# A change to a kernel

A Trainium2 kernel in Tile. Each change is traced through the code before it is run; then its result is given, and at the end why.

## The inputs

From the reference program:

~~~python
kernel_name = 'mk_sandwich_d1_jaxref_r4_75e187'
~~~

The reference program's inputs, by name, type and shape:

~~~text
L0_attn_hidden_states: float32 [8, 512, 1024]
L0_attn_Wq: float32 [1024, 1024]
L0_attn_Wk: float32 [1024, 1024]
L0_attn_Wv: float32 [1024, 1024]
L0_attn_Wo: float32 [1024, 1024]
L0_ffn_weight: float32 [1024, 1024]
L0_ffn_bias: float32 [1024]
L0_ffn_lora_A: float32 [3, 16, 1024]
L0_ffn_lora_B: float32 [3, 1024, 16]
L0_ffn_lora_start_indices: int32 [4]
~~~

## The kernel

This version passes the check below. Parts that the changes do not touch are left out, as marked.

~~~python
from collections import defaultdict
from contextlib import ExitStack
import concourse.bass as bass
import concourse.tile as tile
from concourse import mybir
from concourse.bass import ts
from concourse.masks import make_identity
from concourse._compat import with_exitstack
F32 = mybir.dt.float32
I32 = mybir.dt.int32
AF = mybir.ActivationFunctionType
ALU = mybir.AluOpType
PSUM = bass.MemoryType.PSUM
DRAM = bass.MemoryType.DRAM
P = 128
B, S, E = 8, 512, 1024
HEADS, HD = 16, 64
NT = S // P
NK = E // P
NH = NK // 2
HT = S // 2
NG = 2
HALF = 512
NLORA, RANK = 3, 16
NR = NLORA * RANK
EPS = 1e-5
MASK_VAL = -1e9
ALL = slice(None)
PRODUCTS = [
# ... lines 30 to 37 left out
NP = len(PRODUCTS)
GROUPS = {
# ... lines 40 to 47 left out
ORDER = ["P1", "P2", "P4", "P5", "P7", "P6", "P3"]
LAST = ["P1", "P6", "P5", "P7", "P2", "P4", "P3"]
SUB = 256
SUBS = {
# ... lines 52 to 59 left out
SLOTS = ["P6", "P1", "P3", "P5", "P4", "P7", "P2"]
QK = {"P1": "A", "P2": "B", "P6": "D", "P7": "E", "P4": "F", "P5": "D", "P3": "E"}
ACCS = {"a": 1, "b": 2, "c": 2, "d": 1}
SLOT_L = {"L11": 0, "L12": 1, "S3": 2, "L22": 3, "S1": 4, "S2": 5, "S4": 6}
SLOT_R = {"R11": 0, "R21": 1, "T3": 2, "R22": 3, "T1": 4, "T2": 5, "T4": 6}
SUM_R = ((4, 2, 0), (5, 3, 4), (6, 1, 5), (2, 3, 2))
SUM_L = ((4, 2, 3, ALU.add), (5, 4, 0, ALU.subtract), (2, 0, 2, ALU.subtract), (6, 1, 5, ALU.subtract))
LORA = {
    "P2": (0, (0, 1, 6)), "P3": (0, (2, 3, 7)), "P7": (1, (2, 3, 7)), "P4": (1, (4, 5, 8)),
}
LORA_SUB = {"P2": (0, 0), "P3": (0, 1), "P7": (1, 1), "P4": (1, 2)}
class Product:
    def __init__(self, nc, pool, tmp, shape, name, mm, dest):
        self.nc, self.pool, self.tmp, self.shape, self.name = nc, pool, tmp, shape, name
        self.mm, self.dest = mm, dest
        self.acc, self.t = {}, {}
    def product(self, n):
        a = PRODUCTS[n][2]
        first = a not in self.acc
        if first:
            self.acc[a] = self.pool.tile(self.shape, F32, tag="acc", name=f"acc{a}_{self.name}")
        self.mm(self.acc[a], n, first)
    def _tmp(self, n):
        self.t[n] = self.tmp.tile(self.shape, F32, tag=n, name=f"{n}_{self.name}")
        return self.t[n]
    def drain(self, n):
        nc, t, acc = self.nc, self.t, self.acc
        add = lambda out, x, a: nc.vector.tensor_tensor(out, acc[a], x, op=ALU.add)
        if n == 1:
            nc.scalar.copy(self._tmp("p1"), acc["a"])
        elif n == 2:
            add(self._tmp("u2"), t["p1"], "b")
        elif n == 4:
            add(t["p1"], t["p1"], "b")
            add(self.dest(1, 1), t["p1"], "c")
        elif n == 5:
            nc.scalar.copy(self.dest(0, 0), acc["a"])
        elif n == 6:
            add(self.dest(1, 0), t["p1"], "d")
        elif n == 7:
            add(self.dest(0, 1), t["u2"], "c")
@with_exitstack
def sandwich_kernel(
# ... lines 103 to 116 left out
):
    nc = tc.nc
    ctx.enter_context(tc.manual_schedule())
    const = ctx.enter_context(tc.tile_pool(name="const", bufs=1))
    dram = ctx.enter_context(tc.tile_pool(name="dram", bufs=1, space=DRAM))
    ident = const.tile([P, P], F32, name="ident")
    make_identity(nc, ident)
    eps = const.tile([P, 1], F32, name="eps")
    nc.gpsimd.memset(eps, EPS)
    eps_sd = const.tile([P, 1], F32, name="eps_sd")
    attn = [dram.tile([P, NG, 2, 7, 2, P], F32, name=f"attn_{b}") for b in range(B)]
    x1d = [dram.tile([P, NT, E], F32, name=f"x1_{b}") for b in range(B)]
    x1t = [dram.tile([P, NT, NK, P], F32, name=f"x1t_{b}") for b in range(B)]
    htd = [dram.tile([P, S], F32, name=f"ht_{b}") for b in range(B)]
    vd = [dram.tile([P, NT, E], F32, name=f"vd_{b}") for b in range(B)]
    xop = [dram.tile([P, 49, 2, 2, P], F32, name=f"xop_{n}") for n in range(B // 2)]
    wqk_d = [dram.tile([P, 49, 2, 2, P], F32, name=f"wqk_{g}") for g in range(NG)]
    w2_d = {n: dram.tile([P, 8, 49, 64], F32, name=f"{n}_d") for n in ("wo", "wf")}
    events = defaultdict(list)
    def run(tick, filler):
        evs = events.pop(tick, [])
        got = []
        for e in evs:
            if isinstance(e, tuple) and e[0] == "pe":
                got.append(e[1]())
        if filler:
            filler()
        got = iter(got)
        for e in evs:
            if not isinstance(e, tuple):
                e()
            elif e[0] == "post":
                e[1](next(got))
    def at(tick, fn, kind=None):
        events[tick].append((kind, fn) if kind else fn)
    def run_rest():
        for k in sorted(events):
            run(k, None)
        assert not events, sorted(events)
    N2 = len(GROUPS) * NP
    env = {}
    LW = {"wv": {}, "wo": {}, "wf": {}}
    RX = {}
    C = {}
    hts = {}
    role = {n: i for i, n in enumerate(("R11", "R21", "R12", "R22", "T1", "T2", "T4"))}
    def load_left(pool, src, n, tag):
        i, j = int(n[1]) - 1, int(n[2]) - 1
        t = LW["wv"]["S3" if n == "L21" else n] = pool.tile([P, 7, 2, SUB], F32, tag=tag, name=f"wv_{n}")
        nc.sync.dma_start(out=t[:, 0:4], in_=src[i, j])
    def sub_left(n, step, eng):
        t = LW["wv"][n]
        out, x, y, op = SUM_L[step]
        eng.tensor_tensor(t[:, out], t[:, x], t[:, y], op=op)
    def sum_left(pool, n, part, eng):
        W = LW["wv"]
        x, y, op = {
            "S1": ("S3", "L22", ALU.add), "S3": ("L11", "S3", ALU.subtract),
            "S2": ("S1", "L11", ALU.subtract), "S4": ("L12", "S2", ALU.subtract),
        }[n]
        c = slice(2 * part, min(2 * part + 2, 7))
        if n not in W:
            W[n] = pool.tile([P, 7, 2, SUB], F32, tag=n, name=f"wv_{n}")
        eng.tensor_tensor(W[n][:, c], W[x][:, c], W[y][:, c], op=op)
    def load_sums(pool, name, n, tag, queue=nc.sync):
        t = LW[name][n] = pool.tile([P, 8, 7, 64], F32, tag=tag, name=f"{name}_{n}")
        queue.dma_start(out=t, in_=w2_d[name][:, :, 7 * SLOT_L[n] : 7 * SLOT_L[n] + 7])
    def open_right(pool, q, n):
        RX[q, n] = pool.tile([P, 7, 2, P], F32, tag=f"g{role[n]}", name=f"{n}_{q}")
    def load_right(pool, q, n):
        g, h = int(n[1]) - 1, int(n[2]) - 1
        open_right(pool, q, n)
        if q < B:
            nc.sync.dma_start(out=RX[q, n], in_=attn[q][:, g, h])
            return
        src = x1t[q - B]
        nc.sync.dma_start(
            out=RX[q, n][:, 0:4].rearrange("p (t k) c n -> p t (k c n)", t=2),
            in_=src[:, 2 * h : 2 * h + 2, ts(g, NH), :].rearrange("p t k n -> p t (k n)"),
        )
    def sub_right(q, n, eng):
        t = RX[q, n]
        for out, x, y in SUM_R:
            eng.tensor_tensor(t[:, out], t[:, x], t[:, y], op=ALU.subtract)
    def sum_right(pool, q, n, eng, part=slice(0, 3)):
        x, y = {"T1": ("R12", "R11"), "T2": ("R22", "T1"), "T4": ("R21", "T2"), "T3": ("R22", "R12")}[n]
        if (q, n) in RX:
            pass
        elif n == "T3":
            RX[q, n] = RX[q, "R12"]
        else:
            open_right(pool, q, n)
        for c in (slice(0, 2), slice(2, 4), slice(4, 7))[part]:
            eng.tensor_tensor(RX[q, n][:, c], RX[q, x][:, c], RX[q, y][:, c], op=ALU.subtract)
    def next_roles():
        old = dict(role)
        for new, was in (("R11", "R11"), ("R21", "R21"), ("R12", "T4"), ("R22", "T1"),
                         ("T1", "R12"), ("T2", "T2"), ("T4", "R22")):
            role[new] = old[was]
    def open_c(q, tag):
        first = q >= 0 and (tag == "A" or tag in ("c11", "c21") and q % 2 == 0)
        two = q >= 0 and tag in ("c12", "c22")
        C[q, tag] = env["cl" if first else "cp"].tile(
            [P, 2, HALF], F32, tag=tag, bufs=1 + two, name=f"{tag}_{q}"
        )
    class Group:
        def __init__(self, q, g):
            self.q, self.name = q, f"{q}_{g}"
            self.L, self.R, self.tag = GROUPS[g]
            self.W = LW["wv" if q < 0 else "wo" if q < B else "wf"]
            self.lora = LORA.get(g) if q >= B else None
            self.acc, self.t, self.opened = {}, {}, False
        def product(self, p):
            l, r, a = SUBS[p]
            first = a not in self.acc
            if first:
                self.acc[a] = env["acc"].tile(
# ... lines 234 to 237 left out
            for k in range(2):
# ... lines 239 to 242 left out
                nc.tensor.matmul(
                    acc, lhsT=right[:, SLOT_R[r], k, :], rhs=moving,
                    start=(first and k == 0), stop=True, skip_group_check=True,
                )
            if self.lora and p in LORA_SUB:
                half, cols = self.lora
                i, c = LORA_SUB[p]
# ... lines 250 to 254 left out
        def dest(self, i, j):
            if not self.opened:
                self.opened = True
                open_c(self.q, self.tag)
            return C[self.q, self.tag][:, j, ts(i, SUB)]
        def drain(self, p):
            acc, t = self.acc, self.t
            add = lambda out, x, a: nc.vector.tensor_tensor(out, acc[a], x, op=ALU.add)
            if p == "P1":
                env["u2"].reverse()
                for n, pool in (("p1", env["p1"]), ("u2", env["u2"][0])):
                    t[n] = pool.tile([P, SUB], F32, tag=n, name=f"{n}_{self.name}")
                nc.scalar.copy(t["p1"], acc["a"])
                add(t["u2"], t["p1"], "b")
            elif p == "P7":
                add(t["p1"], t["p1"], "b")
                add(self.dest(1, 1), t["p1"], "c")
                add(self.dest(1, 0), t["p1"], "d")
            elif p == "P2":
                nc.scalar.copy(self.dest(0, 0), acc["a"])
            elif p == "P3":
                add(self.dest(0, 1), t["u2"], "c")
    def combine(q, out, x, y, eng):
        for j in (ALL,) if eng is nc.vector else (0, 1):
            eng.tensor_tensor(C[q, out][:, j], C[q, x][:, j], C[q, y][:, j], op=ALU.add)
    COMBINE = (
        (18, nc.vector, "c11", "c11", "A"), (38, nc.gpsimd, "c21", "c21", "c12"),
# ... lines 282 to 284 left out
    )
    def products(q0, count, order, first=0):
        cur, before, todo = None, None, None
        def fill(q, g, p):
            nonlocal cur, before, todo
            if p == 0:
                before = cur
                cur = Group(q, order(q)[g]) if q < q0 + count else None
            name = SLOTS[p]
            group = before if name == "P3" else cur
            if group:
                group.product(name)
            if todo:
                todo[0].drain(todo[1])
            todo = (group, name) if group else None
        for n in range(first, count * N2 + 4):
            q, m = divmod(n, N2)
            g, p = divmod(m, NP)
            run(n, lambda q=q, g=g, p=p: fill(q0 + q, g, p))
    ln = {}
    def stats(key, srcs, step):
        small = env["small"]
        if step == 0:
            ln[key] = small.tile([P, 2, 6], F32, tag="bnst", name=f"bn_{key}")
        if step < 2:
            nc.vector.bn_stats(ln[key][:, step, :], srcs[step])
        if step == 1:
            mv = small.tile([P, 2], F32, tag="mv", name=f"mv_{key}")
            nc.vector.bn_aggr(mv, ln[key])
            ln[key] = mv
        if step == 2:
            mv = ln[key]
            sd = small.tile([P, 1], F32, tag="sd", name=f"sd_{key}")
            nc.scalar.activation(sd, mv[:, 1:2], AF.Sqrt, bias=eps, scale=1.0)
            ln[key] = mv, sd
        if step == 3:
            mv, sd = ln[key]
            rs = small.tile([P, 1], F32, tag="rstd", name=f"rstd_{key}")
            nc.vector.reciprocal(rs, sd)
            nb = small.tile([P, 1], F32, tag="nb", name=f"nb_{key}")
            nc.vector.tensor_scalar(nb, mv[:, 0:1], rs, -1.0, op0=ALU.mult, op1=ALU.mult)
            ln[key] = rs, nb
    def norm(key, dst, src):
        rs, nb = ln[key]
        nc.scalar.activation(dst, src, AF.Identity, bias=nb, scale=rs)
    stay, operands, early, psum = ExitStack(), ExitStack(), ExitStack(), ExitStack()
    right = lambda to, name, bufs=1: to.enter_context(
        tc.tile_pool(name=name, bufs=bufs, side="right")
# ... lines 333 to 338 left out
    ps_p = env["acc"] = psum.enter_context(tc.tile_pool(name="ps_p0", bufs=1, space=PSUM))
    ps_t = psum.enter_context(tc.tile_pool(name="ps_t0", bufs=2, space=PSUM))
    xp = early.enter_context(tc.tile_pool(name="xp", bufs=4))
    chp = early.enter_context(tc.tile_pool(name="ch0", bufs=2))
    xs = {}
    dve, pool = nc.vector, nc.gpsimd
    def load_x(b, t):
        xs[b, t] = xp.tile([P, E], F32, tag="x", name=f"x_{b}_{t}")
        nc.sync.dma_start(out=xs[b, t], in_=x[b, ts(t, P), :])
    def stats_x(b, t, step):
        stats(f"v{b}_{t}", [xs[b, t][:, ts(h, HALF)] for h in range(2)], step)
    def norm_x(b, t):
        for h in range(2):
            v = xs[b, t][:, ts(h, HALF)]
            norm(f"v{b}_{t}", v, v)
    def transpose_x(b, t, g):
        pt = ps_t.tile([P, NH, P], F32, tag="tp", name=f"ptx_{b}_{t}_{g}")
        for k in range(NH):
            nc.tensor.transpose(pt[:, k, :], xs[b, t][:, ts(NH * g + k, P)], ident)
        return pt
    def keep_x(b, t, g, pt):
        h, c = divmod(t, 2)
        n = f"R{g + 1}{h + 1}"
        if c == 0:
            open_right(gvp, b - B, n)
        nc.scalar.copy(
            RX[b - B, n][:, 2 * c : 2 * c + 2], pt[:, :, :].rearrange("p (k c) n -> p k c n", k=2)
        )
    def store_operand(b, n):
        m = SLOT_R[n]
        nc.sync.dma_start(out=xop[b // 2][:, 7 * m : 7 * m + 7, b % 2], in_=RX[b - B, n])
    def store_v(b, tag, half, h):
        nc.sync.dma_start(out=vd[b][:, 2 * h : 2 * h + 2, ts(half, HALF)], in_=C[b - B, tag])
    def plan_x(b, base):
# ... lines 373 to 386 left out
        for n, k in (("T1", 38), ("T2", 45), ("T4", 52), ("T3", 63)):
            eng = dve if n in ("T1", "T3") else pool
            for m in range(3):
                at(
                    base + k + (m if eng is dve else 0),
                    lambda n=n, m=m, eng=eng: sum_right(gvp, b - B, n, eng, slice(m, m + 1)),
                )
# ... lines 394 to 397 left out
    def prepare(t):
        for m in range(4):
            stats_x(0, t, m)
        norm_x(0, t)
# ... lines 402 to 413 left out
    for k in range(4):
        sub_left("L11", k, dve)
    for n in ("L12", "L22", "S3"):
        for k in range(4):
            sub_left(n, k, pool)
    sub_right(-B, "R11", dve)
    at(0, lambda: sub_right(-B, "R21", dve))
    for t in (2, 3):
        at(t - 2, lambda t=t: prepare(t))
# ... lines 423 to 426 left out
    for k, n in ((5, "R12"), (7, "R22")):
        at(k, lambda n=n: sub_right(-B, n, dve))
    for k, n in ((6, "T1"), (8, "T2"), (9, "T4"), (21, "T3")):
        for m in range(3):
            at(k + m // 2, lambda n=n, m=m: sum_right(gvp, -B, n, dve, slice(m, m + 1)))
    for k, n, eng in ((13, "S1", dve), (18, "S3", dve), (25, "S2", dve), (30, "S4", pool)):
        for m in range(4):
            at(k + m, lambda n=n, m=m, eng=eng: sum_left(wvp, n, m, eng))
    for n, k in (("R11", 1), ("R21", 4), ("R22", 9), ("T1", 12), ("T2", 13), ("T4", 16), ("T3", 30)):
        at(k, lambda n=n: store_operand(0, n))
    for b in range(B):
        base = b * N2
        if b + 1 < B:
            plan_x(b + 1, base)
# ... lines 441 to 444 left out
    def plan_sums(pool, name, src, dst, ticks, eng=nc.gpsimd):
        cell = {}
        def load():
            t = cell["t"] = (pool["ch"] if pool is work2 else pool).tile([P, 7, 7, 64], F32, tag="chunk", name=f"wc_{name}")
            nc.sync.dma_start(out=t[:, 0:4, 0:4], in_=src)
        def sums(m):
            t = cell["t"]
            out, x, y, op = SUM_L[m % 4]
            if m < 4:
                out, x, y = (t[:, i, 0:4] for i in (out, x, y))
            else:
                out, x, y = (t[:, :, i] for i in (out, x, y))
            eng.tensor_tensor(out, x, y, op=op)
        def store():
            nc.sync.dma_start(out=dst, in_=cell["t"][:, :, :, :].rearrange("p r s n -> p (r s) n"))
        first, step, last = ticks
        at(first, load)
        for m in range(8):
            at(first + (4 if pool is chp else 3) + int(m * step), lambda m=m: sums(m))
        at(last, store)
    def plan_part(pool, name, n, ticks, eng=nc.gpsimd):
        if name in NG_NAMES:
            g, (k, w, half) = NG_NAMES[name], (n // 4, n // 2 % 2, n % 2)
            src, dst = wqk[g, k, w, half], wqk_d[g][:, :, k, w, ts(half, 64)]
        else:
            k, c = divmod(n, 4)
            src = {"wo": wo, "wf": wf}[name][k, c]
            dst = w2_d[name][:, n]
        plan_sums(pool, f"{name}_{n}", src, dst, ticks, eng)
    NG_NAMES = {"g0": 0, "g1": 1}
    for n in range(8):
        base = min(n + 1, B - 1) * N2
        if n < B - 1:
            plan_part(chp, "g0", n, (base, 1, base + 16))
        else:
            plan_part(chp, "g0", n, (base, 0.8, base + 11), dve)
    at((B - 1) * N2 + 34, lambda: start_ring())
    UQ = NG * B // 2
    PAIRS = B
    phase_a, chunks, rows_qk, streams, work2 = *(ExitStack() for _ in range(4)), {}
    def start_ring():
        early.close()
        work2["ring"] = streams.enter_context(tc.tile_pool(name="ring", bufs=9))
        for n in range(8):
            load_slot(n)
    slots = {}
    def load_slot(n):
        if n >= UQ * N2:
            return
        u, m = divmod(n, N2)
        g, bp = divmod(u, B // 2)
        l, r, _ = GROUPS[list(QK)[m // NP]]
        sl, sr, _ = PRODUCTS[m % NP]
        slots[n] = []
        for tag, src, i in (
            ("ls", wqk_d[g], 7 * SLOT_L[l] + SLOT_L[sl]), ("xs", xop[bp], 7 * SLOT_R[r] + SLOT_R[sr])
        ):
            t = work2["ring"].tile([P, 2, 2, P], F32, tag=tag, name=f"{tag}_{n}")
            nc.sync.dma_start(out=t, in_=src[:, i])
            slots[n].append(t)
    CU = {}
    def open_cu(u, tag):
        CU[u, tag] = cq.tile([P, 2, 2, 2, 2, P], F32, tag=tag, name=f"{tag}_q{u}")
    def quad_group(u, m):
        n0 = u * N2 + m * NP
        def mm(acc, p, first):
            ls, xs_ = slots.pop(n0 + p)
            for w in range(2):
                for k in range(2):
                    nc.tensor.matmul(
                        acc[:, :, w, :], lhsT=ls[:, k, w, :], rhs=xs_[:, :, k, :],
                        start=(first and w == 0 and k == 0), stop=True, skip_group_check=True,
                    )
        name = list(QK)[m]
        opened = []
        def dest(i, j):
            if not opened:
                opened.append(1)
                open_cu(u, QK[name])
            return CU[u, QK[name]][:, i, j]
        return Product(nc, ps_p, pw, [P, 2, 2, P], f"q{u}_{name}", mm, dest)
    def add_cu(u, out, x, i, eng):
        o, x = CU[u, out][:, i], CU[u, x][:, i]
        eng.tensor_tensor(o, o, x, op=ALU.add)
    qk = {}
    m = {}
    def rotate(u, j, q, step, eng=None):
        e, o = (CU[u, n][:, q] for n in (("B", "F"), ("E", "D"))[j])
        ev, ov = (v.rearrange("p j s w n -> p j (s w) n") for v in (e, o))
        tab = [
            v[:, j * HT : (j + 1) * HT].rearrange("p (j n) -> p j n", j=2).unsqueeze(2)
            .broadcast_to([P, 2, 4, P]) for v in (cos, sin)
        ]
        if step in (0, 2):
            i, v = step // 2, (ov, ev)[step // 2]
            m[i, q] = pw.tile([P, 2, 4, P], F32, tag=f"m{i}", bufs=2 - i, name=f"m{i}_{u}_{j}_{q}")
            nc.vector.tensor_tensor(m[i, q], v, tab[1], op=ALU.mult)
        elif step in (1, 3):
            v = (ov, ev)[step // 2]
            nc.vector.tensor_tensor(v, v, tab[0], op=ALU.mult)
        elif step == 4:
            eng.tensor_tensor(ev, ev, m[0, q], op=ALU.add)
            eng.tensor_tensor(ov, ov, m[1, q], op=ALU.add)
        else:
            for h in range(4):
                i = 2 * q + h // 2
                if (u, i) not in qk:
                    qk[u, i] = work2["qk"].tile([P, NT, 2, 2, P], F32, tag="qk", name=f"qk_{u}_{i}")
                for c, v in ((0, e), (1, o)):
                    r = (h % 2) * HD + c * 32
                    nc.sync.dma_start(
                        out=qk[u, i][r : r + 32, 2 * j : 2 * j + 2], in_=v[h * 32 : (h + 1) * 32]
                    )
    def plan_unit(u, base):
        dve, pool = nc.vector, nc.gpsimd
        end = u + 1 == UQ
        for k, eng, out, x in (
            (15, pool, "B", "A"), (22, pool, "A", "D"), (29, pool, "E", "A"), (36, pool, "F", "E"),
        ):
            for i in range(2):
                at(base + k, lambda out=out, x=x, i=i, eng=eng: add_cu(u, out, x, i, eng))
        for k, i, out, x in (
            (43, 0, "A", "D"), (44, 0, "D", "E"), (44, 1, "A", "D"), (45, 1, "D", "E"),
            (49 if end else 50, 0, "E", "A"), (51 if u else 52, 1, "E", "A"),
        ):
            at(base + k, lambda out=out, x=x, i=i: add_cu(u, out, x, i, dve))
        for j, q, ticks in (
            (0, 0, (38, 39, 40, 41, 42, 44)),
            (0, 1, (41, 42, 45, 46, 47, 49) if end else
                   (42, 46, 47, 48, 49, 51) if u == 0 else (46, 47, 48, 49, 50, 52)),
            (1, 0, (46, 47, 49, 49, 49, 49) if end else
                   (49, 50, 51, 53, 54, 55) if u == 0 else (52, 53, 54, 55, 56, 58)),
            (1, 1, (52, 53, 54, 55, 56, 58) if end else (57, 58, 59, 60, 61, 63)),
        ):
            eng = dve if (end or u == 0) and j and not q else pool
            for step in range(6):
                at(base + ticks[step], lambda j=j, q=q, s=step, e=eng: rotate(u, j, q, s, e))
    ops = {}
    class Pair:
        def __init__(self, u, n):
            self.u = u
            self.i, self.s = divmod(n, 2)
            self.g, bp = divmod(u, B // 2)
            self.b = 2 * bp + self.s
            self.name = f"{u}_{n}"
            self.pr, self.sm, self.ps = {}, {}, {}
        def load(self):
            self.v = work2["v"].tile([P, NT, P], F32, tag="v", name=f"v_{self.name}")
            nc.sync.dma_start(out=self.v, in_=vd[self.b][:, :, ts(NH * self.g + self.i, P)])
        def scores(self, qbs):
            qT, kT = (qk[self.u, self.i][:, :, self.s, w] for w in range(2))
            ps = ps_s.tile([P, 2, S], F32, tag="s", name=f"s_{self.name}_{qbs[0]}")
            at = 0
            for qb in qbs:
                L = (qb + 1) * P
                for j in range(2):
                    r = slice(j * HD, (j + 1) * HD)
                    nc.tensor.matmul(
                        ps[:, j, at : at + L],
                        lhsT=qT[r, qb],
                        rhs=kT[r, : qb + 1],
                        start=True,
                        stop=True,
                    )
                self.ps[qb] = ps[:, :, at : at + L]
                at += L
        def exps(self, qbs):
            pr = work2["work"].tile([P, 2, S], F32, tag="pr", bufs=4, name=f"pr_{self.name}_{qbs[0]}")
            at = 0
            for qb in qbs:
                L = (qb + 1) * P
                v = self.pr[qb] = pr[:, :, at : at + L]
                at += L
                nm = work2["small"].tile([P, 2], F32, tag="nm", name=f"nm_{self.name}_{qb}")
                sm = self.sm[qb] = work2["small"].tile([P, 2], F32, tag="sm", name=f"sm_{self.name}_{qb}")
                for j in range(2):
                    nc.vector.tensor_tensor_reduce(
                        out=v[:, j, :],
                        in0=self.ps[qb][:, j, :],
                        in1=work2["mask"][:, S - L :],
                        scale=-1.0 / HD**0.5,
                        scalar=3.0e38,
                        op0=ALU.add,
                        op1=ALU.min,
                        accum_out=nm[:, j : j + 1],
                    )
                    nc.scalar.activation(
                        v[:, j, :], v[:, j, :], AF.Exp,
                        bias=nm[:, j : j + 1], scale=-1.0, accum_out=sm[:, j : j + 1],
                    )
        def scale(self, qbs):
            for qb in qbs:
                rs = work2["small"].tile([P, 2], F32, tag="rs", name=f"rs_{self.name}_{qb}")
                nc.vector.reciprocal(rs, self.sm[qb])
                for j in range(2):
                    v = self.pr[qb][:, j, :]
                    nc.scalar.mul(v, v, rs[:, j : j + 1])
        def transpose(self, qbs):
            if qbs[0] == 0:
                self.pT = [
                    work2["work"].tile([P, NT, S], F32, tag="pT", name=f"pT_{self.name}_{j}")
                    for j in range(2)
                ]
            self.pt = []
            for j in range(2):
                pt = ps_t.tile([P, NT, P], F32, tag="tp", name=f"ptp_{self.name}_{qbs[0]}_{j}")
                n = 0
                for qb in qbs:
                    for kb in range(qb + 1):
                        nc.tensor.transpose(pt[:, n, :], self.pr[qb][:, j, ts(kb, P)], ident)
                        n += 1
                self.pt.append(pt)
        def keep(self, qbs):
            for j in range(2):
                act = j == 0 and (self.u + 1 < UQ or qbs[0] != 2)
                copy = nc.scalar.copy if act else nc.vector.tensor_copy
                if qbs[0] == 0:
                    copy(self.pT[j][:, 0, 0 : 2 * P], self.pt[j][:, 0:2, :])
                    copy(self.pT[j][:, 1, P : 2 * P], self.pt[j][:, 2, :])
                else:
                    (qb,) = qbs
                    copy(self.pT[j][:, : qb + 1, ts(qb, P)], self.pt[j][:, : qb + 1, :])
        def values(self):
            self.po = po = ps_v.tile([P, S], F32, tag="v", name=f"po_{self.name}")
            for kb in range(NT):
                for j in range(2):
                    nc.tensor.matmul(
                        po[j * HD : (j + 1) * HD, kb * P :],
                        lhsT=self.v[:, kb, ts(j, HD)],
                        rhs=self.pT[j][:, kb, kb * P :],
                        start=(kb == 0),
                        stop=(kb == NT - 1),
                    )
        def store(self):
            key = self.b, self.g
            if key not in ops:
                ops[key] = work2["ops"].tile(
                    [P, 2, 4, 2, P], F32, tag="ops", bufs=2, name=f"ops_{self.b}_{self.g}"
                )
            kq, i = divmod(self.i, 2)
            nc.vector.tensor_copy(
                ops[key][:, :, kq : kq + 3 : 2, i, :],
                self.po[:, :].rearrange("p (h t n) -> p h t n", h=2, t=2),
            )
        def sum(self, step):
            t, name = ops[self.b, self.g], f"opt_{self.b}_{self.g}"
            if step == 0:
                self.t = work2["ops"].tile([P, 2, 3, 2, P], F32, tag="opt", bufs=1, name=name)
            part = lambda i: t[:, :, i] if i < 4 else self.t[:, :, i - 4]
            if step < 4:
                out, x, y = SUM_R[step]
                nc.gpsimd.tensor_tensor(part(out), part(x), part(y), op=ALU.subtract)
            else:
                nc.sync.dma_start(out=attn[self.b][:, self.g, :, 0:4], in_=t)
                nc.sync.dma_start(out=attn[self.b][:, self.g, :, 4:7], in_=self.t)
        def plan(self, base, last=12, alone=False):
            A, B2, C3 = (0, 1), (2,), (3,)
            at(base - 4, self.load)
            for k, qbs in ((0, A), (2, B2), (4, C3)):
                at(base + k - alone, lambda qbs=qbs: self.scores(qbs), "pe")
                at(base + k - alone, lambda _, qbs=qbs: self.exps(qbs), "post")
            for k, qbs in ((6, A), (8, B2), (10, C3)):
                at(base + k - (4 if alone else 2), lambda qbs=qbs: self.scale(qbs))
                at(base + k, lambda qbs=qbs: self.transpose(qbs), "pe")
                at(base + k, lambda _, qbs=qbs: self.keep(qbs), "post")
            at(base + last, self.values, "pe")
            if alone:
                last += 2
                at(base + last, self.store)
            else:
                at(base + last, lambda _: self.store(), "post")
            if self.i == NH - 1:
                for m, k in enumerate((0, 0, 0, 0, 1) if alone else (1, 2, 3, 4, 6)):
                    at(base + last + k, lambda m=m: self.sum(m))
    products(-B, B, lambda q: ORDER)
    psum.close()
    operands.close()
    late = {k - (B * N2 + 4): events[k] for k in sorted(events)}
    events.clear()
    events.update(late)
    cq, pw, trig = (
        streams.enter_context(tc.tile_pool(name=name, bufs=1)) for name in ("cq", "pw", "trig")
    )
    ps_p = phase_a.enter_context(tc.tile_pool(name="ps_p", bufs=3, space=PSUM))
    ps_s = phase_a.enter_context(tc.tile_pool(name="ps_s", bufs=1, space=PSUM))
    ps_t = phase_a.enter_context(tc.tile_pool(name="ps_t", bufs=2, space=PSUM))
    ps_v = phase_a.enter_context(tc.tile_pool(name="ps_v", bufs=1, space=PSUM))
    cos = trig.tile([P, S], F32, name="cos")
    sin = trig.tile([P, S], F32, name="sin")
    idx_sb = const.tile([P, B + 2], F32, name="idx_sb")
    sel = const.tile([P, B], F32, name="sel")
    def start_attention():
        stay.close()
        for name, bufs in (("small", 4), ("ops", 2), ("v", 3), ("work", 2), ("ac", 1), ("qk", 5), ("ch", 1)):
            to = {"ac": rows_qk, "qk": rows_qk, "ch": chunks}.get(name, phase_a)
            work2[name] = right(to, name, bufs)
        ac = work2["ac"]
        mask = work2["mask"] = ac.tile([P, S], F32, name="mask")
        nc.sync.dma_start(out=cos, in_=rope[0])
        nc.sync.dma_start(out=sin, in_=rope[1])
        nc.gpsimd.memset(mask, 0.0)
        nc.gpsimd.affine_select(
            out=mask[:, S - P :], in_=mask[:, S - P :], compare_op=ALU.is_ge, fill=MASK_VAL,
            base=0, pattern=[[-1, P]], channel_multiplier=1,
        )
        select_adapters(ac)
    def select_adapters(ac):
        nc.sync.dma_start(out=idx_sb, in_=lora_idx)
        st_i = ac.tile([P, 4], I32, name="st_i")
        nc.sync.dma_start(out=st_i, in_=starts.to_broadcast([P, 4]))
        st_f = ac.tile([P, 4], F32, name="st_f")
        nc.vector.tensor_copy(st_f, st_i)
        le = ac.tile([P, 4, B], F32, name="le")
        for n in range(4):
            nc.vector.tensor_scalar(
                le[:, n, :], idx_sb[:, 2:], st_f[:, n : n + 1], None, op0=ALU.is_ge
            )
        low = ac.tile([P, B], F32, name="low")
        nc.vector.tensor_scalar(low, le[:, 0, :], -1.0, 2.0, op0=ALU.mult, op1=ALU.add)
        nc.vector.tensor_tensor(low, low, le[:, 1, :], op=ALU.mult)
        nc.vector.tensor_tensor(low, low, le[:, 0, :], op=ALU.add)
        nc.vector.tensor_scalar(sel, le[:, 3, :], 3.0, None, op0=ALU.add)
        nc.vector.tensor_tensor(sel, sel, low, op=ALU.subtract)
        nc.vector.tensor_tensor(sel, sel, le[:, 2, :], op=ALU.mult)
        nc.vector.tensor_tensor(sel, sel, low, op=ALU.add)
        nc.vector.tensor_scalar(sel, sel, idx_sb[:, 0:1], None, op0=ALU.is_equal)
    at(24, start_attention)
    todo = [(w, n) for w in ("g1", "wo", "wf") for n in range(8)]
    for u in range(UQ + 1):
        for k in () if u in (0, UQ) else (4, 13, 22, 31) if u in (4, 5, 6) else (9, 19, 29):
            base = u * N2 + k
            plan_part(work2, *todo.pop(0), (base, 0.5, base + 7))
    assert not todo
    cur = before = tl = None
    def unit_product(n):
        nonlocal cur, before
        u, m = divmod(n, N2)
        m, p = divmod(m, NP)
        if p == 0:
            before, cur = cur, quad_group(u, m)
        cur.product(p)
        if p:
            cur.drain(p)
        elif before:
            before.drain(NP)
        load_slot(n + 8)
    AHEAD = 3 * NP
    def first_product(n):
        nonlocal cur, before
        m, p = divmod(n, NP)
        if p == 0:
            L, R, tag = GROUPS[ORDER[m]]
            def mm(acc, p, first):
                l, r, _ = PRODUCTS[p]
                for k in range(2):
                    nc.tensor.matmul(
                        acc, lhsT=RX[0, R][:, SLOT_R[r], k, :],
                        rhs=LW["wo"][L][:, 4 * k : 4 * k + 4, SLOT_L[l], :],
                        start=(first and k == 0), stop=True, skip_group_check=True,
                    )
            def dest(i, j):
                if (0, tag) not in C:
                    open_c(0, tag)
                return C[0, tag][:, j, ts(i, SUB)]
            before, cur = cur, Product(nc, ps_p, tl, [P, SUB], f"0_{ORDER[m]}", mm, dest)
        cur.product(p)
        if p:
            cur.drain(p)
        elif before:
            before.drain(NP)
    for u in range(UQ + 1):
        base = u * N2
        if u < UQ:
            plan_unit(u, base)
        if 0 < u < UQ - 1:
            for n in range(PAIRS):
                Pair(u - 1, n).plan(base + 10 + (n * N2 + PAIRS // 2) // PAIRS)
        elif u == UQ - 1:
            for n in range(PAIRS):
                Pair(u - 1, n).plan(base + 9 + 5 * n, last=11)
            for n in range(PAIRS):
                Pair(u, n).plan(base + 51 + 6 * n, alone=True)
        if u < UQ:
            for n in range(base, base + N2):
                run(n, lambda n=n: unit_product(n))
        else:
            run(base, lambda: cur.drain(NP))
            for k in range(base + 1, base + 10):
                run(k, None)
            streams.close()
            chunks.close()
            wop, gp, cl = (tc.alloc_tile_pool(name=name, bufs=1) for name in ("w2", "g2", "cl"))
            env["cl"] = cl
            tl = tc.alloc_tile_pool(name="tl", bufs=1)
            for k, n in (
                (10, "R11"), (10, "L11"), (15, "R12"), (17, "R22"), (21, "L12"), (24, "R21"), (31, "L22"), (42, "S1"),
            ):
                if n in ("R11", "R12", "R21", "R22"):
                    at(base + k, lambda n=n: load_right(gp, 0, n))
                else:
                    at(base + k, lambda n=n: load_sums(wop, "wo", n, n))
            for k, n in ((21, "T1"), (26, "T2"), (32, "T4"), (44, "T3")):
                for m in range(3):
                    at(base + k + m, lambda n=n, m=m: sum_right(gp, 0, n, nc.gpsimd, slice(m, m + 1)))
            at(base + 52, lambda: combine(0, "c11", "c11", "A", nc.vector))
            cur, ticks = None, [*range(20, 44, 3), *range(44, 57)]
            for k in range(10, 57):
                if k in (54, 56):
                    n = {54: "S2", 56: "S4"}[k]
                    load_sums(wop2, "wo", n, n)
                if k == 49:
                    rows_qk.close()
                    wop2 = tc.alloc_tile_pool(name="w2b", bufs=1)
                    load_sums(wop2, "wo", "S3", "S3")
                if k in ticks:
                    run(base + k, lambda n=ticks.index(k): first_product(n))
                else:
                    run(base + k, None)
            cur.drain(NP)
            run_rest()
    phase_a.close()
    with ExitStack() as a:
        rows = a.enter_context(tc.tile_pool(name="rows", bufs=3, side="right"))
        lc = a.enter_context(tc.tile_pool(name="lc", bufs=1, side="right"))
        cp = a.enter_context(tc.tile_pool(name="cp", bufs=1, side="right"))
        small = a.enter_context(tc.tile_pool(name="small2", bufs=3, side="right"))
        tmp = a.enter_context(tc.tile_pool(name="tmp2", bufs=1, side="right"))
        ps_p = a.enter_context(tc.tile_pool(name="ps_p2", bufs=1, space=PSUM))
        ps_t = a.enter_context(tc.tile_pool(name="ps_t2", bufs=2, space=PSUM))
        env.update(acc=ps_p, cp=cp, p1=tl, u2=[tl, tmp], small=small)
        la_sb = lc.tile([P, NK, HD], F32, name="la_sb")
        lb_sb = env["lb"] = lc.tile([P, E], F32, name="lb_sb")
        def load_adapters():
            nc.gpsimd.memset(la_sb, 0.0)
            nc.sync.dma_start(out=la_sb[:, :, 0:NR], in_=lora_a.rearrange("(k p) r -> p k r", p=P))
            nc.gpsimd.memset(lb_sb, 0.0)
            nc.sync.dma_start(out=lb_sb[0:NR, :], in_=lora_b)
            nc.sync.dma_start(out=lb_sb[HD : HD + NR, :], in_=lora_b)
            nc.sync.dma_start(out=lb_sb[NR : NR + 1, :], in_=bias)
        at(N2 + 30, load_adapters)
        NQ = 2 * B
        hto = {}
        def load_ht(b):
            t = hts[b] = lc.tile([P, 9, P], F32, tag="htb", name=f"htb_{b}")
            nc.sync.dma_start(out=t[:, 0:4], in_=htd[b][:, :].rearrange("p (t n) -> p t n", t=NT))
        def sub_ht(b):
            t = hts[b]
            nc.gpsimd.tensor_tensor(t[:, 4:6], t[:, 0:2], t[:, 2:4], op=ALU.subtract)
            nc.gpsimd.tensor_tensor(t[:, 6:9], t[:, 0:6:2], t[:, 1:6:2], op=ALU.subtract)
        def halves(q, t):
            h, j = divmod(t, 2)
            tags = (("c11", "c21"), ("c12", "c22") if q + 1 == NQ else ("c22", "c12"))[h]
            return [C[q, tag][:, j, :] for tag in tags]
        row = {}
        def load_row(q, t):
            row[q, t] = rows.tile([P, E], F32, tag="row", name=f"row_{q}_{t}")
            src = x[q, ts(t, P), :] if q < B else x1d[q - B][:, t, :]
            nc.sync.dma_start(out=row[q, t], in_=src)
        def add_row(q, t, h):
            c = halves(q, t)[h]
            nc.gpsimd.tensor_tensor(c, c, row[q, t][:, ts(h, HALF)], op=ALU.add)
        def store_rows(q, t):
            for h, c in enumerate(halves(q, t)):
                dst = x1d[q][:, t, ts(h, HALF)] if q < B else out[q - B, ts(t, P), ts(h, HALF)]
                nc.sync.dma_start(out=dst, in_=c)
        xT = {}
        def transpose_x1(q, t, g):
            if (q, t // 2) not in xT:
                xT[q, t // 2] = cp.tile([P, 2, NK, P], F32, tag="xT", name=f"xT_{q}_{t // 2}")
            pt = ps_t.tile([P, NH, P], F32, tag="tp", name=f"ptf_{q}_{t}_{g}")
            for k in range(NH):
                nc.tensor.transpose(pt[:, k, :], row[q, t][:, ts(NH * g + k, P)], ident)
            return pt
        def keep_x1(q, t, g, pt):
            nc.scalar.copy(xT[q, t // 2][:, t % 2, ts(g, NH), :], pt)
        def lora_in(q, h):
            ph = ps_t.tile([P, NH, P], F32, tag="tp", name=f"ph_{q}_{h}")
            for k in range(NK):
                r = (k % 2) * HD
                nc.tensor.matmul(
                    ph[r : r + HD, 0:2, :], lhsT=la_sb[:, k, :], rhs=xT[q, h][:, :, k, :],
                    start=(k < 2), stop=(k >= NK - 2),
                )
            return ph
        def lora_keep(q, h, ph):
            ht = hto[q, h] = lc.tile([P, 2 * P], F32, tag="ht", name=f"ht_{q}_{h}")
            nc.vector.tensor_scalar(
                ht, ph[:, 0:2, :], sel[:, q : q + 1], idx_sb[:, 1:2], op0=ALU.mult, op1=ALU.add
            )
        def store_x1(q, h):
            nc.sync.dma_start(out=htd[q][:, h * 2 * P : (h + 1) * 2 * P], in_=hto[q, h])
            nc.sync.dma_start(out=x1t[q][:, 2 * h : 2 * h + 2], in_=xT[q, h])
        def plan_right(q, base):
# ... lines 938 to 944 left out
            for n, k in (("T1", 44 if q == 1 else 38), ("T2", 45), ("T4", 52), ("T3", 63)):
                eng = nc.vector if q >= B and n in ("T1", "T3") else nc.gpsimd
                for m in range(3):
                    at(
# ... lines 949 to 951 left out
        def plan_left(base):
            for n, k in zip(("L11", "L12", "L22", "S1", "S3", "S2", "S4"), (10, 22, 34, 46, 56, 64, 72)):
                pool = wop2 if n in ("S3", "S2", "S4") else wop
                at(base + k, lambda n=n, pool=pool: load_sums(pool, "wf", n, n))
# ... lines 956 to 981 left out
        def plan_last(q, base):
            def ready(t, h):
                key = f"y{q}_{t}"
                if key not in ln:
                    ln[key] = small.tile([P, 2, 6], F32, tag="bnst", name=f"bn_{key}")
                nc.vector.bn_stats(ln[key][:, h, :], halves(q, t)[h])
            def moments_of(t):
                key = f"y{q}_{t}"
                mv = small.tile([P, 2], F32, tag="mv", name=f"mv_{key}")
                nc.vector.bn_aggr(mv, ln[key])
                sd = small.tile([P, 1], F32, tag="sd", name=f"sd_{key}")
                nc.scalar.activation(sd, mv[:, 1:2], AF.Sqrt, bias=eps, scale=1.0)
                ln[key] = mv, sd
            def end(t, h, eng):
                key = f"y{q}_{t}"
                c = halves(q, t)[h]
                norm(key, c, c)
                eng.tensor_tensor(c, c, row[q, t][:, ts(h, HALF)], op=ALU.add)
                nc.sync.dma_start(out=out[q - B, ts(t, P), ts(h, HALF)], in_=c)
            def sum_c12(j):
                nc.vector.tensor_tensor(
                    C[q, "c12"][:, j, :], C[q, "A"][:, j, :], C[q, "U"][:, j, :], op=ALU.add
                )
            dve, pool = nc.vector, nc.gpsimd
            for t in range(3):
                at(base + 34, lambda t=t: load_row(q, t))
            for t in range(2):
                at(base + 46 + t, lambda t=t: [ready(t, 0), ready(t, 1), moments_of(t)])
                at(base + 47 + t, lambda t=t: [stats(f"y{q}_{t}", None, 3), end(t, 0, pool), end(t, 1, pool)])
            at(base + 48, lambda: [load_row(q, 3), ready(2, 1)])
            at(base + 49, lambda: [sum_c12(0), ready(2, 0), moments_of(2), ready(3, 1)])
            at(base + 52, lambda: [sum_c12(1), ready(3, 0), moments_of(3), stats(f"y{q}_2", None, 3),
                                   stats(f"y{q}_3", None, 3)])
            at(base + 53, lambda: [end(2, 0, pool), end(2, 1, dve), end(3, 0, pool), end(3, 1, dve)])
        for q in range(NQ):
            base = q * N2
            if q + 1 < NQ:
                plan_right(q + 1, base)
            if q >= B - 1 and q + 1 < NQ:
                k = 10 if q == B - 1 else 52
                at(base + k, lambda q=q: load_ht(q + 1 - B))
                at(base + k + (6 if q == B - 1 else 1), lambda q=q: sub_ht(q + 1 - B))
            if q == B - 1:
                plan_left(base)
            dve, pool = nc.vector, nc.gpsimd
            for k, e, res, l, r in (
                (18, dve, "c11", "c11", "A"), (38, pool, "c21", "c21", "c12"), (45, dve, "U", "U", "A"),
                (46, dve, "c22", "c22", "U"), (47, pool, "c21", "c21", "U"),
                (48, dve, "c12", "c12", "c22"), (52, dve, "c22", "c22", "A"),
            ) if q + 1 < NQ else (
                (18, dve, "U", "U", "A"), (31, dve, "c12", "c12", "U"), (33, dve, "U", "U", "c22"),
                (34, pool, "c22", "c22", "c12"), (39, pool, "c11", "c11", "A"),
                (45, dve, "c21", "c21", "c12"),
            ):
                if base + k >= AHEAD:
# ... lines 1037 to 1045 left out
_OUTS = [((B, S, E), "float32")]
def _shape_constants():
# ... lines 1048 to 1052 left out
    rope = np.stack([np.tile(np.cos(ang).T, (4, 1)), np.tile(np.sin(ang).T, (4, 1))])
# ... lines 1054 to 1071 left out
):
# ... lines 1073 to 1075 left out
    def by_octets(w):
        w = np.asarray(w).reshape(2, 2, 2, P, NG, 2, 4, HD // 2, 2)
        w = w.transpose(4, 2, 3, 8, 0, 5, 1, 6, 7).reshape(NG, 2, P, 4, 4, 2, 64)
        return w.transpose(0, 1, 5, 2, 3, 4, 6)
    def by_quarters(w):
        w = np.asarray(w).reshape(2, 2, 2, P, 2, 2, SUB)
        return w.transpose(4, 0, 3, 5, 1, 2, 6).reshape(2, 2, P, 4, 2, SUB)
    def by_parts(w):
        w = w.reshape(2, 2, P, 4, 2, 4, 64).transpose(4, 5, 2, 0, 1, 3, 6)
        return w.reshape(2, 4, P, 4, 4, 64)
# ... lines 1086 to 1101 left out
    for name, a in given.items():
        a = np.ascontiguousarray(a)
        arrays[f"in_{name}_dram"] = a
        args.append(
            nc.dram_tensor(
# ... lines 1107 to 1109 left out
    for i, (shape, dtype) in enumerate(_OUTS):
        args.append(
            nc.dram_tensor(
# ... lines 1113 to 1120 left out
~~~

## The check

Each version is built for the chip and then run in the instruction-level simulator with its race detector on. The run must end, and the outputs must be finite and agree with the reference within bounds. A version can fail by a data race, a semaphore race, a deadlock, NaN or inf, wrong values, a read of memory that it has not written, or a refusal by the build. The simulator fills memory that was never written with NaN and refuses most reads of bytes that still belong to an earlier tile. Tile gives a tile its slot at its first write; tiles of one tag take their slots in the order in which the code first writes them, while other ready work may be reordered; a deadlock over slots is found when the kernel is built.

## Change 1, to the kernel above

~~~diff
--- before.py
+++ after.py
@@ -542,9 +542,9 @@
         elif step in (1, 3):
             v = (ov, ev)[step // 2]
             nc.vector.tensor_tensor(v, v, tab[0], op=ALU.mult)
-        elif step == 4:
-            eng.tensor_tensor(ev, ev, m[0, q], op=ALU.add)
-            eng.tensor_tensor(ov, ov, m[1, q], op=ALU.add)
+        elif step in (4, 5):
+            v = (ev, ov)[step - 4]
+            eng.tensor_tensor(v, v, m[step - 4, q], op=ALU.add)
         else:
             for h in range(4):
                 i = 2 * q + h // 2
@@ -565,19 +565,25 @@
                 at(base + k, lambda out=out, x=x, i=i, eng=eng: add_cu(u, out, x, i, eng))
         for k, i, out, x in (
             (43, 0, "A", "D"), (44, 0, "D", "E"), (44, 1, "A", "D"), (45, 1, "D", "E"),
-            (49 if end else 50, 0, "E", "A"), (51 if u else 52, 1, "E", "A"),
+            (49 if end else 50, 0, "E", "A"), (51, 1, "E", "A"),
+        ) if u else (
+            (44, 0, "A", "D"), (45, 1, "A", "D"), (46, 0, "D", "E"), (47, 1, "D", "E"),
+            (50, 0, "E", "A"), (51, 1, "E", "A"),
         ):
             at(base + k, lambda out=out, x=x, i=i: add_cu(u, out, x, i, dve))
         for j, q, ticks in (
-            (0, 0, (38, 39, 40, 41, 42, 44)),
-            (0, 1, (41, 42, 45, 46, 47, 49) if end else
-                   (42, 46, 47, 48, 49, 51) if u == 0 else (46, 47, 48, 49, 50, 52)),
-            (1, 0, (46, 47, 49, 49, 49, 49) if end else
-                   (49, 50, 51, 53, 54, 55) if u == 0 else (52, 53, 54, 55, 56, 58)),
-            (1, 1, (52, 53, 54, 55, 56, 58) if end else (57, 58, 59, 60, 61, 63)),
+            (0, 0, (38, 39, 40, 41, 42, 43, 44)),
+            (0, 1, (48, 49, 52, 53, 54, 55, 56)),
+            (1, 0, (55, 56, 57, 58, 59, 60, 60)),
+            (1, 1, (61, 62, 62, 63, 64, 64, 65)),
+        ) if u == 0 else (
+            (0, 0, (38, 39, 40, 41, 42, 42, 44)),
+            (0, 1, (41, 42, 45, 46, 47, 47, 49) if end else (46, 47, 48, 49, 50, 50, 52)),
+            (1, 0, (46, 47, 49, 49, 49, 49, 49) if end else (52, 53, 54, 55, 56, 56, 58)),
+            (1, 1, (52, 53, 54, 55, 56, 56, 58) if end else (57, 58, 59, 60, 61, 61, 63)),
         ):
-            eng = dve if (end or u == 0) and j and not q else pool
-            for step in range(6):
+            eng = dve if u == 0 or end and j and not q else pool
+            for step in range(7):
                 at(base + ticks[step], lambda j=j, q=q, s=step, e=eng: rotate(u, j, q, s, e))
     ops = {}
     class Pair:
@@ -752,6 +758,8 @@
         nc.sync.dma_start(out=idx_sb, in_=lora_idx)
         st_i = ac.tile([P, 4], I32, name="st_i")
         nc.sync.dma_start(out=st_i, in_=starts.to_broadcast([P, 4]))
+        at(33, lambda: compare_starts(ac, st_i))
+    def compare_starts(ac, st_i):
         st_f = ac.tile([P, 4], F32, name="st_f")
         nc.vector.tensor_copy(st_f, st_i)
         le = ac.tile([P, 4, B], F32, name="le")
@@ -818,7 +826,8 @@
             plan_unit(u, base)
         if 0 < u < UQ - 1:
             for n in range(PAIRS):
-                Pair(u - 1, n).plan(base + 10 + (n * N2 + PAIRS // 2) // PAIRS)
+                first = 10 if u > 1 else 12
+                Pair(u - 1, n).plan(base + first + (n * (N2 + 10 - first) + PAIRS // 2) // PAIRS)
         elif u == UQ - 1:
             for n in range(PAIRS):
                 Pair(u - 1, n).plan(base + 9 + 5 * n, last=11)
~~~

### Trace

1. The diff, hunk by hunk.
- Hunk 1, `rotate`: step 4 splits into step 4 (`ev += m[0, q]`) and step 5 (`ov += m[1, q]`); the `qk` DMAs become step 6. Touches `CU`, tags `m0` (bufs 2), `m1` (bufs 1), `qk` (bufs 5).
- Hunk 2, `plan_unit`: new `add_cu` and `rotate` ticks for u = 0, seven-entry tuples elsewhere, all u = 0 adds on VectorE. Touches `cq` tags A, B, D, E, F (bufs 1).
- Hunk 3: the arithmetic of `select_adapters` moves to tick 33 as `compare_starts`; touches `st_f`, `le`, `low`, `sel`.
- Hunk 4: the Pair bases of unit 0 (planned at u = 1) move; touches `qk`, `v`, `pr`, `pT`, `ps_s`, `ps_t`, `ps_v`.

2. Constants. `at((B - 1) * N2 + 34, ...)` and `SLOT_L` with 7 × 7 = 49 slots give NP = 7, N2 = 49. UQ = 2·8/2 = 8. In `run`, plain events execute after the filler, in registration order. `drain(p)` runs at the tick of product p (0-based), `drain(7)` at the next group's first tick.

3. Units u > 0. Steps 4 and 5 share a tick in every tuple (42,42; 50,50; 56,56; 61,61; the `end` ones likewise), are registered in step order, on the same `eng`. `u == 0 or end and j and not q` reduces to the old condition when u > 0. The `add_cu` entry `(51, 1, "E", "A")` equals the old `51 if u`. The instruction stream is the same as before.

4. Lifetimes of the C tiles. Group m starts at tick 7m: A (P1) 0, B 7, D (P6) 14, E (P7) 21, F 28, D (P5) 35, E (P3) 42. `dest` opens the tile at `drain(4)`, tick 7m+4, writes (1,1) there, (0,0) at +5, (1,0) at +6, (0,1) at +7. So second D: opened 39, half i=0 complete at 42, i=1 at 41. Second E: opened 46, with E[:,1,1] written at 46, E[:,0,0] at 47, E[:,1,0] at 48, E[:,0,1] at 49. `open_cu` overwrites `CU[u, "E"]` at tick 46, in the filler.

5. Which E does `("D", "E")` read? `add_cu` looks up `CU[u, x]` when the lambda runs. Old ticks: (44, 0, D, E) and (45, 1, D, E), both before 46, so they read the P7 tile, summed with A at 29. New ticks for u = 0: `(46, 0, "D", "E")` and `(47, 1, "D", "E")`. At tick 46, `run` calls `filler()` first: `unit_product(46)` has m = 6, p = 4, `cur.drain(4)` executes `add(self.dest(1, 1), t["p1"], "c")`, and `dest` calls `open_cu(0, "E")`. Only then the plain event `add_cu(0, "D", "E", 0, dve)` runs and takes `CU[0, "E"][:, 0]` of the new tile.

6. Checking the mapping of group 6 to tag E. `name = list(QK)[m]`; QK's keys are P1, P2, P6, P7, P4, P5, P3, so m = 6 is P3 with tag "E". The passing code agrees: `(50, 0, "E", "A")` comes after tick 49 (49 for `end`, after the `cur.drain(NP)` filler), and the D,E adds stop at 45, one tick before the reopening. Check of drain timing: tick 46 is p = 46 − 42 = 4, and `elif n == 4` holds the first `dest` call. The count stands.

7. What the add at 46 reads. The new tile `E_q0` has at that point only [:, 1, 1] written. The read covers [:, 0], both j: 2·2·2·128 floats, 4 KiB per partition. Its writers, `drain(5)` for (0,0) at tick 47 and `drain(7)` for (0,1) at tick 49, come later in program order, so they are ordered after the read, not before. `cq` has `bufs=1`, so tag E has one slot, and these bytes still hold the P7 tile of the same name. The read lands on bytes that the new tile has never written and that belong to the earlier tile; the simulator refuses this. The old tile's accessors all end by tick 40 (rotate) and 36 (`F += E`)... that bracket needs correction: rotate with j = 0 uses B and F, not E, so the last reader of the old E is the add at 36, and its slot is released in time for the write at 46 without a cycle.

8. Tick 47: `add_cu(0, "D", "E", 1)` reads new E[:, 1]; (1,1) is written at 46, (1,0) only at 48. A second read of the same kind, one tick later. Even if allowed, half of it would be the P3 product instead of the P7 sum, giving wrong values.

9. A,D before D,E. (44, 0, A, D) precedes (46, 0, D, E) and (45, 1) precedes (47, 1), so A takes the unmodified D. A's last reader is at 51; unit 1 opens A at 49+4 = 53, which is after it.

10. Rotate for u = 0 against unit 1's reopenings: B at 49+11 = 60, D at 49+18 = 67, E at 49+25 = 74, and the keys are (0, tag), so lookups stay valid. (0,1) reads B and F until its DMAs at 56, before 60. (1,0) starts at 55, after E[:,0] += A at 50; (1,1) ends at 65, before 67. These slot waits point backward in program order.

11. Tags `m0`, `m1`. `m1` (one slot): written 40, read 43; written 52, read 55; written 57, read 60; written 62, read 64; unit 1 writes at 89. `m0` (two slots): 38/42, 48/54, 55/59, 61/64. Keys `m[i, q]`: (0,0) is rewritten at 55 after its read at 42, (0,1) at 61 after 54. Each reader precedes the next writer.

12. Pair bases at u = 1: 49 + 12 + (47n+4)//8 gives 61, 67, 73, 79, 85, 90, 96, 102. Pair 0 scores at 61 on `qk[0, 0]`, whose last DMAs are at 60. Pair 4 (i = 2) at 85 follows 65. Pair 7's last event is `sum(4)` at 102+12+6 = 120; the old base was 59 + 347//8 = 102, unchanged. Minimum spacing is 5 (85 to 90), which u = 7 also has, with `last=11`; here `values` at 97 reads the `pT` of pair 4, while pair 5's first `keep` is at 96. `pT` has two slots and each pair takes two. Pair 5's copy at 96 needs a slot freed by `values` at 97. On TensorE, pair 5's transposes at 96 precede `values` and need `tp` slots freed by pair 4's keep at 95. `values` needs `ps_v`, freed by pair 3's store at 91, and pair 4's `pT` from 95. None depends on the blocked copy, so the wait resolves with no cycle.

13. `compare_starts` at 33: registered at tick 24, before 33 is popped. `ac` is open until `rows_qk.close()`; `st_i`, `idx_sb` are loaded at 24; `sel` is first read in `lora_keep`, far later. Operands are unchanged.

14. Weighing. Steps 5 to 7 hold on every schedule and are met at tick 46 of unit 0, before any other suspect place. The wrong values of step 8 come after it, and the slot wait of step 12 resolves. The forecast is a refused read of bytes still belonging to the earlier E tile.

Verdict before the run: it reads memory that it has not written, or goes out of bounds (chance of passing: 3 in 100).

### Result

The version read memory that it had not written, or went out of bounds.

~~~text
RuntimeError: Attempt to read data for sbuf tensor E_q0_3765 (id: 581) accessed memory that's potentially conflicting with
  - E_q0_3515 (line 507, id: 523)
~~~

## Trying a fix

Steps 4 to 8 found this fault. The read goes through `E_q0_3765` (id 581), the tile that `drain(4)` opens at tick 46, while the bytes still conflict with `E_q0_3515` (id 523, line 507), the P7 tile. The new ticks 46 and 47 of the D,E adds set it off.

~~~diff
--- before.py
+++ after.py
@@ -568,5 +568,5 @@
             (49 if end else 50, 0, "E", "A"), (51, 1, "E", "A"),
         ) if u else (
-            (44, 0, "A", "D"), (45, 1, "A", "D"), (46, 0, "D", "E"), (47, 1, "D", "E"),
+            (44, 0, "A", "D"), (45, 1, "A", "D"), (45, 0, "D", "E"), (45, 1, "D", "E"),
             (50, 0, "E", "A"), (51, 1, "E", "A"),
         ):
~~~

At tick 45 `CU[0, "E"]` is still the P7 tile, and the reopening at 46 follows both reads. D is complete by 42, and each A,D add is registered before its D,E add, so A still takes the unmodified D. Rotation of D starts only at 55. The chief remaining risk is the wait for `pT`: pair 5 first writes it at 96, before pair 4 reads its own at 97. The dependencies show no cycle, so passing is likely. Chance of passing: 87 in 100.

The patched version passed the check.

The pass confirms that both D,E adds read the P7 tile at tick 45. The patch cures the fault, though it was not run on a chip. It gives up the later ticks 46 and 47 and puts three of these adds on tick 45; the ticks 43 to 45 of the units `u > 0` also come before the reopening. The `pT` wait named in the forecast caused no deadlock. The other hunks ran only together.

## Why change 1 failed

The rule comes from the code: `add_cu` looks up `CU[u, x]` when its tick runs, `run` calls `filler()` before plain events, and `open_cu` rebinds the key. Before the change the D,E adds stood at 44 and 45, before the filler of tick 46 reopens tag E.

A chip would be harmed (not run). The add at 46 would find the old sum still in the slot, but the add at 47 would take P3's `[:, 1, 1]` in place of the P7 sum.

The trace in hindsight. Steps 5 to 7 decided it, by the real cause. Two phrases were false. One is step 7's "end by tick 40 (rotate)". Before tick 46 `rotate` runs only with j = 0, on B and F, so the old E's last access is the add at 36, as the step itself corrected. The other is step 1's "all u = 0 adds on VectorE": only the `rotate` adds move there, and the `add_cu` events at 15, 22, 29 and 36 stay on `pool`.

Step 2 inferred NP = 7 and N2 = 49 without the left-out `PRODUCTS` and `GROUPS`; the conflict between two `E_q0` tiles agrees with it. The second read, of step 8, is mended by the same patched line. The patched version keeps the Pair bases, so the `pT` wait of step 12 (copy at 96, `values` at 97) builds without deadlock.

To carry over. When a scheduled event that looks up its tile by key at run time is moved later, compute the tick at which that key is rebound to a new tile and check that an event meant for the old tile still runs before the rebinding. Here the filler runs ahead of plain events on the same tick, so a plain event needs an earlier tick.
